# A change to a kernel

A Trainium2 kernel in raw Bass. Each change is traced through the code before it is run; then its result is given, and at the end why.

## The kernel

This version passes the check below. Parts that the changes do not touch are left out, as marked.

~~~python
from contextlib import ExitStack
import concourse.bass as bass
from concourse import mybir
F32 = mybir.dt.float32
F32R = mybir.dt.float32r
F16 = mybir.dt.float16
BF16 = mybir.dt.bfloat16
ALU = mybir.AluOpType
ACT = mybir.ActivationFunctionType
AX_X = mybir.AxisListType.X
P = 128
EPS = 1e-5
def decoder_layer(nc, x, ctx_in, wq, wk, wv, wo, cols, bv, bo, wg, w1, b1, w2, b2, out):
    B, S, D = x.shape
    E, _, F = w1.shape
    H = 16
    DH = D // H
    C = D // P
    HC = H // C
    HQ = HC // 2
    FC = F // P
    PAIR = 2
    BLK = 4
    NPAIR = B // PAIR
    NBLK = B // BLK
    TOK = BLK * S
    VW = DH + 1
    QUADS = PAIR * C * 2
    UNITS = PAIR * C
    SC = 4
    SLOTS = FC + BLK
    STEPS = SC * SLOTS
    RING = 4
    PIECES = 4
    PW = C * F // PIECES
    assert S == P and C == 2 and DH == 16 and TOK == 512 and E == 2 * SC
    with ExitStack() as ctx:
        def sb(name, shape, dt=F32):
            return ctx.enter_context(nc.sbuf_tensor(name, shape, dt))
        def sem(name):
            return ctx.enter_context(nc.semaphore(name))
        ident = sb("ident", [P, P])
        head_mask = sb("head_mask", [P, HC])
# ... lines 44 to 55 left out
        wg_hi = sb("wg_hi", [P, C, P], F32R)
        wg_lo = sb("wg_lo", [P, C, P], F32R)
        b1_all = sb("b1_all", [P, E * FC])
        b2_raw = sb("b2_raw", [E, D])
        b2_hi = sb("b2_hi", [E, D], F32R)
        b2_lo = sb("b2_lo", [E, D], F32R)
# ... lines 62 to 64 left out
        ctx_sb = sb("ctx_sb", [P, PAIR, D])
        x_bo = sb("x_bo", [P, PAIR, D])
        xt_hi = sb("xt_hi", [P, C, PAIR * S], F32R)
        xt_lo = sb("xt_lo", [P, C, PAIR * S], F32R)
# ... lines 69 to 79 stand in the diff
        v_lo = sb("v_lo", [P, PAIR, H, VW], BF16)
        neg_max = sb("neg_max", [P, QUADS, HQ])
        probs = sb("probs", [P, 2, 2, HQ, S])
        pt_hi = sb("pt_hi", [P, 2, HQ, S], F16)
# ... lines 84 to 89 left out
        spare = sb("spare", [P, 5])
        var_eps = sb("var_eps", [P, 3, BLK])
        rstd = sb("rstd", [P, 3, BLK])
        y1t = sb("y1t", [P, C, PAIR, S])
        ctx_t = sb("ctx_t", [P, C, PAIR, S])
        exp_k = sb("exp_k", [P, C, PAIR, S])
        exp_uk = sb("exp_uk", [P, C, PAIR, S])
        inc_a = sb("inc_a", [P, C, PAIR, S])
        inc_b = sb("inc_b", [P, C, PAIR, S])
        x2 = sb("x2", [P, BLK, D])
        x2t_hi = sb("x2t_hi", [P, C, TOK], F32R)
        x2t_lo = sb("x2t_lo", [P, C, TOK], F32R)
        logits = sb("logits", [P, BLK, E])
        route_exps = sb("route_exps", [P, BLK, E])
        route_max = sb("route_max", [P, BLK])
        route_sum = sb("route_sum", [P, BLK])
        route_inv = sb("route_inv", [P, BLK])
        gate = sb("gate", [P, BLK, E])
        w1_raw = sb("w1_raw", [P, C * F])
        w2_raw = sb("w2_raw", [P, C * F])
        w1_hi = sb("w1_hi", [P, C * F], F32R)
        w1_lo = sb("w1_lo", [P, C * F], F32R)
        w2_hi = sb("w2_hi", [P, C * F], F32R)
# ... lines 113 to 116 left out
        acc = sb("acc", [P, BLK, D])
        w1h = w1_hi[:].rearrange("p (c f) -> p c f", c=C)
        w1l = w1_lo[:].rearrange("p (c f) -> p c f", c=C)
        w2h = w2_hi[:].rearrange("p (c d) -> p c d", c=FC)
        w2l = w2_lo[:].rearrange("p (c d) -> p c d", c=FC)
# ... lines 122 to 131 stand in the diff
        def by_chunk(t):
            return t[:].rearrange("p (c n) -> p c n", c=C)
        def by_head(t):
            return t[:].rearrange("p (h t) -> p h t", h=HQ)
        def by_tile(t):
            return t[:].rearrange("p (j d) -> p j d", j=PAIR)
# ... lines 138 to 158 left out
        k_rest_ready = sem("k_rest_ready")
        kd_ready = sem("kd_ready")
        v_step = sem("v_step")
        scores_ps = sem("scores_ps")
# ... lines 163 to 185 left out
        xa_step = sem("xa_step")
        mix_a_ready = sem("mix_a_ready")
        mix_ready = sem("mix_ready")
        x2_ps = sem("x2_ps")
        ln2_step = sem("ln2_step")
        ln2_eps = sem("ln2_eps")
        ln2_rstd = sem("ln2_rstd")
        x2_ready = sem("x2_ready")
        x2t_ps = sem("x2t_ps")
        x2t_hi_ready = sem("x2t_hi_ready")
        x2t_ready = sem("x2t_ready")
        logits_t_ps = sem("logits_t_ps")
        logits_t_ready = sem("logits_t_ready")
        logits_ps = sem("logits_ps")
        route_step = sem("route_step")
        route_exp = sem("route_exp")
        gate_ready = sem("gate_ready")
        gate_t_ps = sem("gate_t_ps")
# ... lines 204 to 210 stand in the diff
        out_ready = sem("out_ready")
        stored = sem("stored")
        w1_loaded = sem("w1_loaded")
        w2_loaded = sem("w2_loaded")
        w1_hi_ready = sem("w1_hi_ready")
        w1_ready = sem("w1_ready")
        w2_hi_ready = sem("w2_hi_ready")
        w2_ready = sem("w2_ready")
        up_done = sem("up_done")
        gelu_done = sem("gelu_done")
# ... lines 221 to 227 left out
        def _(sp):
            def load_pair(p):
                sp.wait_ge(y1_sum, p)
                sp.dma_start(x_in[:], x[bass.ds(PAIR * p, PAIR)].rearrange("j s d -> s j d")).then_inc(x_loaded, 16)
                sp.wait_ge(ctx_t_ps, p)
# ... lines 233 to 247 stand in the diff
                             w.rearrange("(c p) d -> p c d", p=P)).then_inc(proj_loaded, 16)
            sp.dma_start(bqk[:], cols[:, 0:2, :]).then_inc(consts_loaded, 16)
            sp.dma_start(wu[:], cols[:, 2:4, :]).then_inc(consts_loaded, 16)
            sp.dma_start(bv_all[:], bv.rearrange("(a d) -> a d", a=1).to_broadcast([P, D])).then_inc(consts_loaded, 16)
            sp.dma_start(bo_all[:], bo.rearrange("(a d) -> a d", a=1).to_broadcast([P, D])).then_inc(consts_loaded, 16)
            for c in range(C):
                sp.dma_start(wg_raw[:, c, :], wg[c]).then_inc(consts_loaded, 16)
            sp.dma_start(b1_all[:], b1).then_inc(consts_loaded, 16)
            sp.dma_start(b2_raw[:], b2).then_inc(consts_loaded, 16)
            sp.dma_start(ctx_sb[:], ctx_in[0:PAIR].rearrange("j s d -> s j d")).then_inc(ctx_loaded, 16)
            load_w1(0, 0)
# ... lines 259 to 277 stand in the diff
                nc.tensor.matmul(ps, hi, rhs_hi, start=first, stop=False)
                nc.tensor.matmul(ps, hi, rhs_lo, start=False, stop=False)
                return nc.tensor.matmul(ps, lo, rhs_hi, start=False, stop=last)
            def project(ps, which, c):
                for kc in range(C):
                    cols = slice(c * P, (c + 1) * P)
                    mm = product(ps, proj_hi[:, which, kc, cols], proj_lo[:, which, kc, cols],
# ... lines 285 to 292 left out
            def turn(dst, src):
                for c in range(C):
                    for j in range(PAIR):
                        mm = nc.tensor.transpose(dst[:, c, j * S:(j + 1) * S], src[:, j, c * P:(c + 1) * P], ident[:])
                return mm
            def scores(p, u):
# ... lines 299 to 301 left out
                rows = slice(j * S, (j + 1) * S)
                if u == 2:
                    pe.wait_ge(att_ready, UNITS * p + 2)
                for i in range(2):
                    if u % 2:
# ... lines 307 to 313 stand in the diff
                    pe.wait_ge(probs_ready, QUADS * p + (g + 1))
                    for h in range(HQ):
                        mm = nc.tensor.transpose(by_head(bank[2 + i])[:, h, :], probs[:, u % 2, i, h, :], ident[:])
                    mm.then_inc(pt_ps, 1)
# ... lines 318 to 336 left out
            def attend(p, s):
                if s == X_STEP:
                    pe.wait_ge(x_loaded, 16 * (p + 1))
                    turn(by_chunk(bank[0]), x_in).then_inc(xt_ps, 1)
                if s == QK_STEP:
                    pe.wait_ge(xt_ready, p + 1)
                    project(by_chunk(bank[1])[:, 0, :], 0, 0)
                    project(by_chunk(bank[1])[:, 1, :], 0, 1).then_inc(q_ps, 1)
                    project(by_chunk(bank[2])[:, 0, :], 1, 0)
                    project(by_chunk(bank[2])[:, 1, :], 1, 1).then_inc(k_ps, 1)
                if s == V_STEP:
                    project_rows(by_tile(bank[3])[:, 0, :], 2, 0)
                    project_rows(by_tile(bank[3])[:, 1, :], 2, 1).then_inc(v_ps, 1)
                if s == SCORE_STEP[0]:
                    pe.wait_ge(q_ready, p + 1)
                for u in range(UNITS):
                    if s == SCORE_STEP[u]:
                        scores(p, u)
                    if s == TURN_STEP[u]:
                        turn_probs(p, u)
                    if s == VALUE_STEP[u]:
                        weigh_values(p, u)
                if s == ATT_STEP:
                    pe.wait_ge(att_ready, UNITS * (p + 1))
                    turn(by_chunk(bank[2]), att).then_inc(att_t_ps, 1)
                if s == WO_STEP:
                    pe.wait_ge(att_t_ready, p + 1)
                    project_rows(by_tile(bank[3])[:, 0, :], 3, 0)
                    project_rows(by_tile(bank[3])[:, 1, :], 3, 1).then_inc(wo_ps, 1)
                if s == CTX_STEP:
                    pe.wait_ge(ctx_loaded, 16 * (p + 1))
                    turn(by_chunk(bank[1]), ctx_sb).then_inc(ctx_t_ps, 1)
                if s == Y1_STEP:
                    pe.wait_ge(y1_ready, p + 1)
                    turn(by_chunk(bank[0]), y1).then_inc(y1t_ps, 1)
                if s == BACK_STEP:
                    pe.wait_ge(mix_ready, p + 1)
                    for j in range(PAIR):
# ... lines 375 to 404 stand in the diff
                if c >= 2:
                    pe.wait_ge(gelu_done, FC * n + (c - 1))
                cols = slice(c * P, (c + 1) * P)
                for kc in range(C):
                    mm = product(up_ps[c % 2][:], w1h[:, kc, cols], w1l[:, kc, cols],
                                 x2t_hi[:, kc, :], x2t_lo[:, kc, :], kc == 0, kc == C - 1)
                mm.then_inc(up_done, 1)
            def down(n, t):
                if t == 0:
                    pe.wait_ge(w2_ready, PIECES * (n + 1))
                if t >= 2:
                    pe.wait_ge(added, BLK * n + (t - 1))
                rows = slice(t * S, (t + 1) * S)
                for c in range(FC):
                    if t == 0:
                        pe.wait_ge(h_ready, FC * n + (c + 1))
                    mm = product(down_ps[t % 2][:, 0:D], h_hi[:, c, rows], h_lo[:, c, rows],
                                 w2h[:, c, :], w2l[:, c, :], c == 0, c == FC - 1)
                mm.then_inc(down_done, 1)
# ... lines 424 to 445 stand in the diff
                for t in range(BLK):
                    down(e + (NBLK - 1) * E, t)
        @block.scalar
        def _(act):
            def split_hi(dst, src, i):
                cols = slice(i * PW, (i + 1) * PW)
                return nc.scalar.activation(dst[:, cols], src[:, cols], ACT.Copy)
            def attend(p, s):
                if s == X_STEP:
                    act.wait_ge(xt_ps, p + 1)
                    nc.scalar.activation(xt_hi[:], by_chunk(bank[0]), ACT.Copy).then_inc(xt_hi_ready, 1)
                if s == QK_STEP:
                    act.wait_ge(q_ps, p + 1)
                    for dst in (q_all, q_hi):
                        for c in range(C):
                            a = nc.scalar.activation(dst[:, c, :], by_chunk(bank[1])[:, c, :], ACT.Identity,
# ... lines 462 to 468 stand in the diff
                    a.then_inc(k_hi_ready, 1)
                for u in range(UNITS):
                    if s == EXP_STEP[u]:
                        for i in range(2):
                            act.wait_ge(shifted, QUADS * p + (2 * u + i + 1))
                            nc.scalar.activation(probs[:, u % 2, i], probs[:, u % 2, i], ACT.Exp).then_inc(probs_ready, 1)
# ... lines 475 to 487 left out
                if s == XEXP_STEP:
                    act.wait_ge(y1t_ps, p + 1)
                    k = by_cjt(bank[0])
                    nc.scalar.activation(y1t[:], k, ACT.Copy)
                    nc.scalar.activation(exp_k[:], k, ACT.Exp)
                    nc.scalar.activation(inc_b[:, :, :, 2:S], k[:, :, :, 1:S - 1], ACT.Exp, scale=-1.0)
# ... lines 494 to 509 stand in the diff
            def hidden(n, e, c):
                act.wait_ge(up_done, FC * n + (c + 1))
# ... lines 512 to 524 stand in the diff
                if i == 0:
                    act.wait_ge(w1_loaded, 16 * (n + 1))
                    if not isinstance(n, int):
                        act.wait_ge(up_done, FC * n)
                split_hi(w1_hi, w1_raw, i).then_inc(w1_hi_ready, 1)
# ... lines 530 to 535 left out
            nc.scalar.activation(wg_hi[:, :, 0:E], wg_raw[:], ACT.Copy).then_inc(act_setup, 1)
            act.wait_ge(proj_loaded, 16 * 4)
            for i in range(4):
                nc.scalar.activation(proj_hi[:, i], w2_raw[:].rearrange("p (i c d) -> p i c d", i=4, c=C)[:, i],
                                     ACT.Copy).then_inc(proj_hi_ready, 1)
# ... lines 541 to 562 stand in the diff
                    hidden(e + (NBLK - 1) * E, e, c)
                for i in range(PIECES):
                    split_w1(e + ((NBLK - 1) * E + 1), i)
# ... lines 566 to 568 left out
        def _(dve):
            def low(dst, src, hi):
                return nc.vector.tensor_tensor(dst, src, hi.bitcast(F32), ALU.subtract)
            def norm(src, dst, which, tiles, step, eps_done, base, summed=None):
                for j in range(tiles):
                    i = nc.vector.bn_stats(stats[:, j, :], src[j])
                i.then_inc(step, 1)
                dve.wait_ge(step, 2 * base + 1)
                nc.vector.tensor_copy(spare[:, which:which + 1], stats[:, 0, 1:2])
                for j in range(tiles):
                    i = nc.vector.bn_aggr(moments[:, which, j, :], stats[:, j, :])
                i.then_inc(step, 1)
                dve.wait_ge(step, 2 * base + 2)
                dve.wait_ge(eps_done, base + 1)
                for j in range(tiles):
                    i = nc.vector.tensor_scalar(dst[j], src[j], moments[:, which, j, 0:1], rstd[:, which, j:j + 1],
                                                ALU.subtract, ALU.mult)
                return i
# ... lines 587 to 598 stand in the diff
                if s == QK_STEP:
# ... lines 600 to 615 stand in the diff
                    nc.vector.tensor_tensor(heads(v_all), heads(v_all), v_hi[:, :, :, 0:DH], ALU.subtract).then_inc(v_step, 1)
                    dve.wait_ge(v_step, 5 * p + 3)
                    nc.vector.tensor_copy(v_mid[:, :, :, 0:DH], heads(v_all)).then_inc(v_step, 1)
                    dve.wait_ge(v_step, 5 * p + 4)
                    nc.vector.tensor_tensor(v_lo[:, :, :, 0:DH], heads(v_all), v_mid[:, :, :, 0:DH], ALU.subtract).then_inc(v_step, 1)
# ... lines 621 to 662 left out
                if s == REC_STEP:
# ... lines 664 to 667 left out
                    dve.wait_ge(xa_step, 6 * p + 1)
                    for i, (state, inc) in enumerate(((scan_a, inc_a), (scan_b, inc_b))):
                        for c in range(C):
                            for j in range(PAIR):
                                o = nc.vector.tensor_tensor_scan(state[:, c, j, :], decay_row[:, i, c, :], inc[:, c, j, :],
                                                                 0.0, ALU.mult, ALU.add)
# ... lines 674 to 680 stand in the diff
                    dve.wait_ge(xa_step, 6 * p + 5)
# ... lines 682 to 728 stand in the diff
                    hidden_lo(n, c)
            def finish(b):
                dve.wait_ge(added, BLK * E * (b + 1))
                tiles = [acc[:, t] for t in range(BLK)]
                norm(tiles, tiles, 2, BLK, ln3_step, ln3_rstd, b).then_inc(out_ready, 1)
# ... lines 734 to 752 left out
            low(b2_lo[:], b2_raw[:], b2_hi[:]).then_inc(dve_setup, 1)
            for i in range(PIECES):
                dve.wait_ge(proj_hi_ready, i + 1)
                low(proj_lo[:, i], w2_raw[:].rearrange("p (i c d) -> p i c d", i=4, c=C)[:, i], proj_hi[:, i])\
# ... lines 757 to 786 stand in the diff
        @block.gpsimd
        def _(pool):
            def root(which, tiles, step, eps_done, rstd_done, base):
                pool.wait_ge(step, 2 * base + 2)
                nc.gpsimd.tensor_tensor(var_eps[:, which, 0:tiles], moments[:, which, 0:tiles, 1], eps_row[:, 0:tiles],
                                        ALU.add).then_inc(eps_done, 1)
# ... lines 793 to 795 left out
            def attend(p, s):
                if s == X_STEP:
                    pool.wait_ge(x_loaded, 16 * (p + 1))
                    for j in range(PAIR):
                        i = nc.gpsimd.tensor_tensor(x_bo[:, j], x_in[:, j], bo_all[:], ALU.add)
                    i.then_inc(x_bo_ready, 1)
                if s == WO_STEP:
                    root(0, PAIR, ln1_step, ln1_eps, ln1_rstd, p)
# ... lines 804 to 810 stand in the diff
                cols = slice(i * PW, (i + 1) * PW)
                return nc.gpsimd.tensor_tensor(dst[:, cols], src[:, cols], hi[:, cols].bitcast(F32), ALU.subtract)
            def split_w2(n, i):
                pool.wait_ge(w2_hi_ready, PIECES * n + (i + 1))
                low(w2_lo, w2_raw, w2_hi, i).then_inc(w2_ready, 1)
            def split_w1(n, i):
                pool.wait_ge(w1_hi_ready, PIECES * n + (i + 1))
                low(w1_lo, w1_raw, w1_hi, i).then_inc(w1_ready, 1)
# ... lines 819 to 827 left out
            nc.gpsimd.affine_select(out=head_mask[:], in_=head_mask[:], compare_op=ALU.is_ge, fill=0.0,
                                    base=0, pattern=[[-DH, HC]], channel_multiplier=1).then_inc(masks_made, 1)
            pool.wait_ge(masks_made, 5)
            nc.gpsimd.affine_select(out=head_mask[:], in_=head_mask[:], compare_op=ALU.is_ge, fill=0.0,
                                    base=DH - 1, pattern=[[DH, HC]], channel_multiplier=-1).then_inc(masks_made, 1)
# ... lines 833 to 851 stand in the diff
                    split_w2(e + (NBLK - 1) * E, i)
                for i in range(PIECES):
                    split_w1(e + ((NBLK - 1) * E + 1), i)
# ... lines 855 to 867 stand in the diff
    import numpy as _np
    import concourse.bacc as _bacc
    from concourse.bass_utils import run_bass_kernel_spmd as _run
    a = {k.replace("L0_", ""): _np.asarray(v) for k, v in inputs.items()}
    D = a["x"].shape[2]
    E, F = a["ffn_b1"].shape
# ... lines 874 to 892 left out
~~~

## The check

Each version is built for the chip and then run in the instruction-level simulator with its race detector on. The run must end, and the outputs must be finite and agree with the reference within bounds. A version can fail by a data race, a semaphore race, a deadlock, NaN or inf, wrong values, a read of memory that it has not written, or a refusal by the build. The simulator fills memory that was never written with NaN and refuses most reads of bytes that still belong to an earlier tile. The race detector takes semaphore waits and drains, with what follows from them, as order. Queue order serves between TensorE's matmuls and transposes, except in the row-tile case below; on another engine it does not order a compute instruction's write after an earlier compute instruction's read, whatever the distance. It also counts as data races, when nothing orders them, two engines on one PSUM bank and 32-partition quadrant, reads included; two matmuls from different row tiles of one tiling mode into one bank and quadrant; and two Pool instructions in which different Q7 cores both read or both write the same 16 partitions, the cores being counted from each operand's start partition. A wait on an engine's compute instruction covers its earlier compute instructions. Most reads of SBUF or PSUM bytes last written under another tensor's name are refused, padding included.

## Change 1, to the kernel above

~~~diff
--- before.py
+++ after.py
@@ -69,11 +69,9 @@
         q_all = sb("q_all", [P, C, PAIR * S])
         q_hi = sb("q_hi", [P, C, PAIR * S], F32R)
         q_lo = sb("q_lo", [P, C, PAIR * S], F32R)
-        k_all = sb("k_all", [P, C, PAIR * S])
+        k_both = sb("k_both", [P, 2, C, PAIR * S])
         k_hi = sb("k_hi", [P, C, PAIR * S], F32R)
-        k_rest = sb("k_rest", [P, C, PAIR * S])
-        kd_hi = sb("kd_hi", [P, PAIR, HC, S], F32R)
-        kd_lo = sb("kd_lo", [P, PAIR, HC, S], F32R)
+        kd = sb("kd", [P, 2, PAIR, HC, S], F32R)
         v_all = sb("v_all", [P, PAIR, D])
         v_hi = sb("v_hi", [P, PAIR, H, VW], BF16)
         v_mid = sb("v_mid", [P, PAIR, H, VW], BF16)
@@ -122,10 +120,8 @@
         gt_hi = xt_hi[:].rearrange("p c n -> p (c n)")[0:E]
         gt_lo = xt_lo[:].rearrange("p c n -> p (c n)")[0:E]
         logits_t = exp_uk[:].rearrange("p c j t -> p (c j t)")
-        scan_a = exp_k
-        scan_b = k_rest[:].rearrange("p c (j t) -> p c j t", j=PAIR)
-        mix = q_all[:].rearrange("p c (j t) -> p c j t", j=PAIR)
-        mix_a = k_all[:].rearrange("p c (j t) -> p c j t", j=PAIR)
+        scan_a, scan_b = inc_a, inc_b
+        mix = exp_k[:]
         up_ps = [ctx.enter_context(nc.psum_tensor(f"up_ps{i}", [P, TOK], F32)) for i in range(2)]
         down_ps = [ctx.enter_context(nc.psum_tensor(f"down_ps{i}", [P, 512], F32)) for i in range(2)]
         bank = [ctx.enter_context(nc.psum_tensor(f"bank{i}", [P, 512], F32)) for i in range(4)]
@@ -204,7 +200,8 @@
         gate_hi_ready = sem("gate_hi_ready")
         gate_t_ready = sem("gate_t_ready")
         b2_ps = sem("b2_ps")
-        acc_ready = sem("acc_ready")
+        acc_free = sem("acc_free")
+        x2_biased = sem("x2_biased")
         ln3_step = sem("ln3_step")
         ln3_eps = sem("ln3_eps")
         ln3_rstd = sem("ln3_rstd")
@@ -233,15 +230,19 @@
                 sp.dma_start(ctx_sb[:], ctx_in[bass.ds(PAIR * p, PAIR)].rearrange("j s d -> s j d")).then_inc(ctx_loaded, 16)
             def load_w1(e, n):
                 sp.wait_ge(w1_ready, PIECES * n)
-                sp.dma_start(w1_raw[:].rearrange("p (c f) -> p c f", c=C),
-                             w1[bass.ds(e, 1)].rearrange("a (c p) f -> p (a c) f", p=P)).then_inc(w1_loaded, 16)
+                w = w1[e] if isinstance(e, int) else w1[bass.ds(e, 1)].rearrange("a r f -> (a r) f")
+                sp.dma_start(w1_raw[:].rearrange("p (c f) -> p c f", c=C), w.rearrange("(c p) f -> p c f", p=P))\
+                    .then_inc(w1_loaded, 16)
             def load_w2(e, n):
                 sp.wait_ge(w2_ready, PIECES * n)
-                sp.dma_start(w2_raw[:].rearrange("p (c d) -> p c d", c=FC),
-                             w2[bass.ds(e, 1)].rearrange("a (c p) d -> p (a c) d", p=P)).then_inc(w2_loaded, 16)
+                w = w2[e] if isinstance(e, int) else w2[bass.ds(e, 1)].rearrange("a r d -> (a r) d")
+                sp.dma_start(w2_raw[:].rearrange("p (c d) -> p c d", c=FC), w.rearrange("(c p) d -> p c d", p=P))\
+                    .then_inc(w2_loaded, 16)
             def store(b):
                 sp.wait_ge(out_ready, b + 1)
                 sp.dma_start(out[bass.ds(BLK * b, BLK)].rearrange("j s d -> s j d"), acc[:]).then_inc(stored, 16)
+                sp.wait_ge(stored, 16 * (b + 1))
+                sp.sem_inc(acc_free, 1)
             sp.dma_start(x_in[:], x[0:PAIR].rearrange("j s d -> s j d")).then_inc(x_loaded, 16)
             for i, w in enumerate((wq, wk, wv, wo)):
                 sp.dma_start(w2_raw[:].rearrange("p (i c d) -> p i c d", i=4, c=C)[:, i],
@@ -259,19 +260,18 @@
             sp.wait_ge(proj_ready, PIECES)
             load_w2(0, 0)
             load_pair(1)
+            sp.sem_inc(acc_free, 1)
             with sp.Fori(0, NBLK - 1) as b:
-                with sp.Fori(0, E // SC) as half:
-                    load_pair(2 * b + half + 2)
-                    for k in range(SC):
-                        after = half * SC + (k + 1) if k < SC - 1 else half * -SC + SC
-                        load_w1(after, b * E + half * SC + (k + 1))
-                        load_w2(after, b * E + half * SC + (k + 1))
+                for e in range(E):
+                    if e % SC == 0:
+                        load_pair(2 * b + (e // SC + 2))
+                    load_w1((e + 1) % E, b * E + (e + 1))
+                    load_w2((e + 1) % E, b * E + (e + 1))
                 store(b)
             with sp.Fori(0, E - 1) as e:
                 load_w1(e + 1, e + ((NBLK - 1) * E + 1))
                 load_w2(e + 1, e + ((NBLK - 1) * E + 1))
             store(NBLK - 1)
-            sp.wait_ge(stored, 16 * NBLK)
         @block.tensor
         def _(pe):
             def product(ps, hi, lo, rhs_hi, rhs_lo, first=True, last=True):
@@ -307,7 +307,7 @@
                         pe.wait_ge(shifted, QUADS * p + (2 * u - 1 + i))
                     heads = slice(i * HQ, (i + 1) * HQ)
                     product(by_head(bank[i]), q_hi[:, c, rows], q_lo[:, c, rows],
-                            kd_hi[:, j, heads, :], kd_lo[:, j, heads, :]).then_inc(scores_ps, 1)
+                            kd[:, 0, j, heads, :], kd[:, 1, j, heads, :]).then_inc(scores_ps, 1)
             def turn_probs(p, u):
                 for i in range(2):
                     g = 2 * u + i
@@ -375,30 +375,35 @@
                         for c in range(C):
                             mm = nc.tensor.transpose(by_tile(bank[2])[:, j, c * P:(c + 1) * P], mix[:, c, j, :], ident[:])
                     mm.then_inc(x2_ps, 1)
-            def route(b):
-                pe.wait_ge(x2_ready, 2 * (b + 1))
-                for c in range(C):
+            def route(b, part):
+                if part == 0:
+                    pe.wait_ge(x2_ready, 2 * (b + 1))
+                    for c in range(C):
+                        for t in range(BLK):
+                            mm = nc.tensor.transpose(bank[c][:, t * S:(t + 1) * S], x2[:, t, c * P:(c + 1) * P], ident[:])
+                        mm.then_inc(x2t_ps, 1)
+                if part == 1:
+                    pe.wait_ge(x2t_ready, C * (b + 1))
+                    for kc in range(C):
+                        mm = product(bank[2][:], wg_hi[:, kc, :], wg_lo[:, kc, :],
+                                     x2t_hi[:, kc, :], x2t_lo[:, kc, :], kc == 0, kc == C - 1)
+                    mm.then_inc(logits_t_ps, 1)
+                if part == 2:
+                    pe.wait_ge(logits_t_ready, b + 1)
                     for t in range(BLK):
-                        mm = nc.tensor.transpose(bank[c][:, t * S:(t + 1) * S], x2[:, t, c * P:(c + 1) * P], ident[:])
-                    mm.then_inc(x2t_ps, 1)
-                pe.wait_ge(x2t_ready, C * (b + 1))
-                for kc in range(C):
-                    mm = product(bank[2][:], wg_hi[:, kc, :], wg_lo[:, kc, :],
-                                 x2t_hi[:, kc, :], x2t_lo[:, kc, :], kc == 0, kc == C - 1)
-                mm.then_inc(logits_t_ps, 1)
-                pe.wait_ge(logits_t_ready, b + 1)
-                for t in range(BLK):
-                    mm = nc.tensor.transpose(bank[3][:, t * P:(t + 1) * P], logits_t[:, t * S:(t + 1) * S], ident[:])
-                mm.then_inc(logits_ps, 1)
-                pe.wait_ge(gate_ready, b + 1)
-                for t in range(BLK):
-                    mm = nc.tensor.transpose(bank[2][0:E, t * S:(t + 1) * S], gate[:, t, :], ident[:])
-                mm.then_inc(gate_t_ps, 1)
-                pe.wait_ge(gate_t_ready, b + 1)
-                for t in range(BLK):
-                    rows = slice(t * S, (t + 1) * S)
-                    mm = product(by_tile(bank[t // 2])[:, t % 2, :], gt_hi[:, rows], gt_lo[:, rows], b2_hi[:], b2_lo[:])
-                mm.then_inc(b2_ps, 1)
+                        mm = nc.tensor.transpose(bank[3][:, t * P:(t + 1) * P], logits_t[:, t * S:(t + 1) * S], ident[:])
+                    mm.then_inc(logits_ps, 1)
+                if part == 3:
+                    pe.wait_ge(gate_ready, b + 1)
+                    for t in range(BLK):
+                        mm = nc.tensor.transpose(bank[2][0:E, t * S:(t + 1) * S], gate[:, t, :], ident[:])
+                    mm.then_inc(gate_t_ps, 1)
+                if part == 4:
+                    pe.wait_ge(gate_t_ready, b + 1)
+                    for t in range(BLK):
+                        rows = slice(t * S, (t + 1) * S)
+                        mm = product(by_tile(bank[t // 2])[:, t % 2, :], gt_hi[:, rows], gt_lo[:, rows], b2_hi[:], b2_lo[:])
+                    mm.then_inc(b2_ps, 1)
             def up(n, c):
                 if c == 0:
                     pe.wait_ge(w1_ready, PIECES * (n + 1))
@@ -424,22 +429,25 @@
             pe.wait_ge(masks_made, MASKS)
             pe.wait_ge(proj_ready, PIECES)
             pe.wait_ge(dve_setup, DVE_SETUP)
-            with pe.Fori(0, 2) as p:
-                for s in range(STEPS):
-                    attend(p, s)
-            route(0)
+            for p, s in ALONE:
+                attend(p, s)
+            for part in range(ROUTE_PARTS):
+                route(0, part)
             with pe.Fori(0, NBLK - 1) as b:
-                with pe.Fori(0, E // SC) as half:
-                    for k in range(SC):
-                        for c in range(FC):
-                            up(b * E + half * SC + k, c)
-                            if k == 0 and c == 0:
-                                pe.wait_ge(acc_ready, b + 1)
-                            attend(2 * b + half + 2, k * SLOTS + c)
-                        for t in range(BLK):
-                            down(b * E + half * SC + k, t)
-                            attend(2 * b + half + 2, k * SLOTS + FC + t)
-                route(b + 1)
+                for e in range(E):
+                    half, k = divmod(e, SC)
+                    for c in range(FC):
+                        up(b * E + e, c)
+                        if (e, c) == (0, 0):
+                            pe.wait_ge(x2_biased, b + 1)
+                        attend(2 * b + (half + 2), k * SLOTS + c)
+                    if e == E - 1:
+                        route(b + 1, 0)
+                    for t in range(BLK):
+                        down(b * E + e, t)
+                        attend(2 * b + (half + 2), k * SLOTS + FC + t)
+                        if e == E - 1:
+                            route(b + 1, t + 1)
             with pe.Fori(0, E) as e:
                 for c in range(FC):
                     up(e + (NBLK - 1) * E, c)
@@ -462,7 +470,7 @@
                                                      bias=bq_scaled[:, c:c + 1], scale=DH ** -0.5)
                     a.then_inc(q_hi_ready, 1)
                     act.wait_ge(k_ps, p + 1)
-                    for dst in (k_all, k_hi):
+                    for dst in (k_both[:, 0], k_hi):
                         for c in range(C):
                             a = nc.scalar.activation(dst[:, c, :], by_chunk(bank[2])[:, c, :], ACT.Identity,
                                                      bias=bqk[:, 1, c:c + 1])
@@ -494,16 +502,20 @@
                     for c in range(C):
                         a = nc.scalar.activation(exp_uk[:, c], k[:, c], ACT.Exp, bias=wu[:, 1, c:c + 1])
                     a.then_inc(exps_ready, 1)
-            def route(b):
-                for c in range(C):
-                    act.wait_ge(x2t_ps, C * b + (c + 1))
-                    nc.scalar.activation(x2t_hi[:, c, :], bank[c][:], ACT.Copy).then_inc(x2t_hi_ready, 1)
-                act.wait_ge(logits_t_ps, b + 1)
-                nc.scalar.activation(logits_t, bank[2][:], ACT.Copy).then_inc(logits_t_ready, 1)
-                act.wait_ge(route_step, 4 * b + 2)
-                nc.scalar.activation(route_exps[:], logits[:], ACT.Exp).then_inc(route_exp, 1)
-                act.wait_ge(gate_t_ps, b + 1)
-                nc.scalar.activation(gt_hi, bank[2][0:E, :], ACT.Copy).then_inc(gate_hi_ready, 1)
+            def route(b, part):
+                if part == 0:
+                    for c in range(C):
+                        act.wait_ge(x2t_ps, C * b + (c + 1))
+                        nc.scalar.activation(x2t_hi[:, c, :], bank[c][:], ACT.Copy).then_inc(x2t_hi_ready, 1)
+                if part == 1:
+                    act.wait_ge(logits_t_ps, b + 1)
+                    nc.scalar.activation(logits_t, bank[2][:], ACT.Copy).then_inc(logits_t_ready, 1)
+                if part == 2:
+                    act.wait_ge(route_step, 4 * b + 2)
+                    nc.scalar.activation(route_exps[:], logits[:], ACT.Exp).then_inc(route_exp, 1)
+                if part == 3:
+                    act.wait_ge(gate_t_ps, b + 1)
+                    nc.scalar.activation(gt_hi, bank[2][0:E, :], ACT.Copy).then_inc(gate_hi_ready, 1)
             def hidden_hi(n, c):
                 act.wait_ge(gelu_done, FC * n + (c + 1))
                 nc.scalar.activation(h_hi[:, c, :], h_all[:, c % RING, :], ACT.Copy).then_inc(h_hi_ready, 1)
@@ -512,13 +524,9 @@
                 if c >= RING:
                     act.wait_ge(h_ready, FC * n + (c - RING + 1))
                 nc.scalar.activation(h_all[:, c % RING, :], up_ps[c % 2][:], ACT.Gelu_apprx_tanh,
-                                     bias=b1_all[:, bass.ds(e * FC + c, 1)]).then_inc(gelu_done, 1)
+                                     bias=b1_all[:, e * FC + c:e * FC + c + 1] if isinstance(e, int) else b1_all[:, bass.ds(e * FC + c, 1)]).then_inc(gelu_done, 1)
                 if c > 0:
                     hidden_hi(n, c - 1)
-                if c < PIECES:
-                    if c == 0:
-                        act.wait_ge(w2_loaded, 16 * (n + 1))
-                    split_hi(w2_hi, w2_raw, c).then_inc(w2_hi_ready, 1)
                 if c == FC - 1:
                     hidden_hi(n, c)
             def split_w1(n, i):
@@ -541,22 +549,23 @@
             for i in range(PIECES):
                 split_w1(0, i)
             act.wait_ge(act_setup, 3)
-            with act.Fori(0, 2) as p:
-                for s in range(STEPS):
-                    attend(p, s)
-            route(0)
-            nc.scalar.activation(spare[:, 4:5], spare[:, 3:4], ACT.Gelu_apprx_tanh)
+            for p, s in ALONE:
+                attend(p, s)
+            for part in range(ROUTE_PARTS):
+                route(0, part)
             with act.Fori(0, NBLK - 1) as b:
-                with act.Fori(0, E // SC) as half:
-                    for k in range(SC):
-                        n = b * E + half * SC + k
-                        for c in range(FC):
-                            hidden(n, half * SC + k, c)
-                            attend(2 * b + half + 2, k * SLOTS + c)
-                        for t in range(BLK):
-                            split_w1(b * E + half * SC + (k + 1), t)
-                            attend(2 * b + half + 2, k * SLOTS + FC + t)
-                route(b + 1)
+                for e in range(E):
+                    half, k = divmod(e, SC)
+                    for c in range(FC):
+                        hidden(b * E + e, e, c)
+                        attend(2 * b + (half + 2), k * SLOTS + c)
+                    if e == E - 1:
+                        route(b + 1, 0)
+                    for t in range(BLK):
+                        split_w1(b * E + (e + 1), t)
+                        attend(2 * b + (half + 2), k * SLOTS + FC + t)
+                        if e == E - 1:
+                            route(b + 1, t + 1)
             nc.scalar.activation(spare[:, 4:5], spare[:, 3:4], ACT.Gelu_apprx_tanh)
             with act.Fori(0, E - 1) as e:
                 for c in range(FC):
@@ -587,12 +596,13 @@
             def diagonal(p, c):
                 if c > 0:
                     dve.wait_ge(scores_ps, QUADS * p + 2 * PAIR * c)
-                for dst, src in ((kd_hi, k_all), (kd_lo, k_rest)):
-                    for h in range(HC):
-                        i = nc.vector.tensor_scalar(dst[:, :, h, :], src[:, c, :].rearrange("p (j t) -> p j t", j=PAIR),
-                                                    head_mask[:, h:h + 1], None, ALU.mult)
+                for h in range(HC):
+                    i = nc.vector.tensor_scalar(kd[:, :, :, h, :], k_both[:, :, c, :].rearrange("p a (j t) -> p a j t", j=PAIR),
+                                                head_mask[:, h:h + 1], None, ALU.mult)
                 i.then_inc(kd_ready, 1)
-            def attend(p, s):
+            def heads(t):
+                return t[:].rearrange("p j (h e) -> p j h e", h=H)
+            def attend(p, half, s):
                 if s == X_STEP:
                     dve.wait_ge(xt_hi_ready, p + 1)
                     low(xt_lo[:], by_chunk(bank[0]), xt_hi[:]).then_inc(xt_ready, 1)
@@ -600,16 +610,15 @@
                     dve.wait_ge(q_hi_ready, p + 1)
                     low(q_lo[:], q_all[:], q_hi[:]).then_inc(q_ready, 1)
                     dve.wait_ge(k_hi_ready, p + 1)
-                    low(k_rest[:], k_all[:], k_hi[:]).then_inc(k_rest_ready, 1)
+                    low(k_both[:, 1], k_both[:, 0], k_hi[:]).then_inc(k_rest_ready, 1)
                     dve.wait_ge(k_rest_ready, p + 1)
                     diagonal(p, 0)
                 if s == V_STEP:
-                    def heads(t):
-                        return t[:].rearrange("p j (h e) -> p j h e", h=H)
                     dve.wait_ge(v_ps, p + 1)
                     for j in range(PAIR):
                         i = nc.vector.tensor_tensor(v_all[:, j], by_tile(bank[3])[:, j], bv_all[:], ALU.add)
                     i.then_inc(v_step, 1)
+                if s == VSPLIT_STEP:
                     dve.wait_ge(v_step, 5 * p + 1)
                     nc.vector.tensor_copy(v_hi[:, :, :, 0:DH], heads(v_all)).then_inc(v_step, 1)
                     dve.wait_ge(v_step, 5 * p + 2)
@@ -674,7 +683,7 @@
                         o.then_inc(xa_step, 1)
                     flat = mix.rearrange("p c j t -> p (c j) t")
                     dve.wait_ge(xa_step, 6 * p + 3)
-                    nc.vector.tensor_tensor(mix, ctx_t[:], scan_b, ALU.mult).then_inc(xa_step, 1)
+                    nc.vector.tensor_tensor(mix, ctx_t[:], scan_b[:], ALU.mult).then_inc(xa_step, 1)
                     dve.wait_ge(xa_step, 6 * p + 4)
                     nc.vector.tensor_tensor(flat, flat, ramp[:].rearrange("p (a t) -> p a t", a=1).to_broadcast([P, C * PAIR, S]),
                                             ALU.add).then_inc(xa_step, 1)
@@ -682,47 +691,54 @@
                     nc.vector.tensor_tensor(mix, mix, exp_uk[:], ALU.mult).then_inc(xa_step, 1)
                     dve.wait_ge(xa_step, 6 * p + 6)
                     dve.wait_ge(mix_a_ready, p + 1)
-                    nc.vector.tensor_tensor(mix, mix, mix_a, ALU.add).then_inc(mix_ready, 1)
+                    nc.vector.tensor_tensor(mix, mix, y1t[:], ALU.add).then_inc(mix_ready, 1)
                 if s == BACK_STEP:
                     dve.wait_ge(x2_ps, p + 1)
-                    norm([by_tile(bank[2])[:, j] for j in range(PAIR)], x2_tiles(p), 1, PAIR, ln2_step, ln2_rstd, p)\
+                    norm([by_tile(bank[2])[:, j] for j in range(PAIR)], [x2[:, PAIR * half + j] for j in range(PAIR)], 1, PAIR, ln2_step, ln2_rstd, p)\
                         .then_inc(x2_ready, 1)
-            half_of = {}
-            def x2_tiles(p):
-                return [x2[:, bass.ds(PAIR * half_of["pair"] + j, 1), :].rearrange("p a d -> p (a d)") for j in range(PAIR)]
-            def route(b):
-                for c in range(C):
-                    dve.wait_ge(x2t_hi_ready, C * b + (c + 1))
-                    low(x2t_lo[:, c, :], bank[c][:], x2t_hi[:, c, :]).then_inc(x2t_ready, 1)
-                dve.wait_ge(logits_ps, b + 1)
-                lg = bank[3][:].rearrange("p (t e) -> p t e", t=BLK)[:, :, 0:E]
-                def over_experts(v):
-                    return v[:].rearrange("p (t a) -> p t a", a=1).to_broadcast([P, BLK, E])
-                nc.vector.tensor_reduce(route_max[:], lg, AX_X, ALU.max, negate=True).then_inc(route_step, 1)
-                dve.wait_ge(route_step, 4 * b + 1)
-                nc.vector.tensor_tensor(logits[:], lg, over_experts(route_max), ALU.add).then_inc(route_step, 1)
-                dve.wait_ge(route_exp, b + 1)
-                nc.vector.tensor_reduce(route_sum[:], route_exps[:], AX_X, ALU.add).then_inc(route_step, 1)
-                dve.wait_ge(route_step, 4 * b + 3)
-                nc.vector.reciprocal(route_inv[:], route_sum[:]).then_inc(route_step, 1)
-                dve.wait_ge(route_step, 4 * b + 4)
-                nc.vector.tensor_tensor(gate[:], route_exps[:], over_experts(route_inv), ALU.mult).then_inc(gate_ready, 1)
-                dve.wait_ge(gate_hi_ready, b + 1)
-                low(gt_lo, bank[2][0:E, :], gt_hi).then_inc(gate_t_ready, 1)
-                dve.wait_ge(b2_ps, b + 1)
-                dve.wait_ge(stored, 16 * b)
-                for i in range(2):
-                    o = nc.vector.tensor_tensor(acc[:, 2 * i:2 * i + 2, :], by_tile(bank[i]), x2[:, 2 * i:2 * i + 2, :], ALU.add)
-                o.then_inc(acc_ready, 1)
+            def over_experts(v):
+                return v[:].rearrange("p (t a) -> p t a", a=1).to_broadcast([P, BLK, E])
+            def route(b, part):
+                if part == 0:
+                    for c in range(C):
+                        dve.wait_ge(x2t_hi_ready, C * b + (c + 1))
+                        low(x2t_lo[:, c, :], bank[c][:], x2t_hi[:, c, :]).then_inc(x2t_ready, 1)
+                if part == 2:
+                    dve.wait_ge(logits_ps, b + 1)
+                    lg = bank[3][:].rearrange("p (t e) -> p t e", t=BLK)[:, :, 0:E]
+                    nc.vector.tensor_reduce(route_max[:], lg, AX_X, ALU.max, negate=True).then_inc(route_step, 1)
+                    dve.wait_ge(route_step, 4 * b + 1)
+                    nc.vector.tensor_tensor(logits[:], lg, over_experts(route_max), ALU.add).then_inc(route_step, 1)
+                    dve.wait_ge(route_exp, b + 1)
+                    nc.vector.tensor_reduce(route_sum[:], route_exps[:], AX_X, ALU.add).then_inc(route_step, 1)
+                    dve.wait_ge(route_step, 4 * b + 3)
+                    nc.vector.reciprocal(route_inv[:], route_sum[:]).then_inc(route_step, 1)
+                if part == 3:
+                    dve.wait_ge(route_step, 4 * b + 4)
+                    nc.vector.tensor_tensor(gate[:], route_exps[:], over_experts(route_inv), ALU.mult).then_inc(gate_ready, 1)
+                    dve.wait_ge(gate_hi_ready, b + 1)
+                    low(gt_lo, bank[2][0:E, :], gt_hi).then_inc(gate_t_ready, 1)
+                if part == 4:
+                    dve.wait_ge(b2_ps, b + 1)
+                    for i in range(2):
+                        pair = x2[:, 2 * i:2 * i + 2, :]
+                        o = nc.vector.tensor_tensor(pair, by_tile(bank[i]), pair, ALU.add)
+                    o.then_inc(x2_biased, 1)
             def hidden_lo(n, c):
                 dve.wait_ge(h_hi_ready, FC * n + (c + 1))
                 low(h_lo[:, c, :], h_all[:, c % RING, :], h_hi[:, c, :]).then_inc(h_ready, 1)
-            def add_expert(n, e, t):
+            def add_expert(n, e, t, first=False):
                 dve.wait_ge(down_done, BLK * n + (t + 1))
-                nc.vector.scalar_tensor_tensor(out=acc[:, t, :], in0=down_ps[t % 2][:, 0:D],
-                                               scalar=gate[:, t, bass.ds(e, 1)], in1=acc[:, t, :],
+                weight = gate[:, t, e:e + 1] if isinstance(e, int) else gate[:, t, bass.ds(e, 1)]
+                nc.vector.scalar_tensor_tensor(out=acc[:, t, :], in0=down_ps[t % 2][:, 0:D], scalar=weight,
+                                               in1=x2[:, t, :] if first else acc[:, t, :],
                                                op0=ALU.mult, op1=ALU.add).then_inc(added, 1)
             def expert_up(n, c):
+                if c < PIECES:
+                    if c == 0:
+                        dve.wait_ge(w2_loaded, 16 * (n + 1))
+                    cols = slice(c * PW, (c + 1) * PW)
+                    nc.vector.tensor_copy(w2_hi[:, cols], w2_raw[:, cols]).then_inc(w2_hi_ready, 1)
                 if c > 0:
                     hidden_lo(n, c - 1)
                 if c == FC - 1:
@@ -757,30 +773,39 @@
                     .then_inc(proj_ready, 1)
             dve.wait_ge(masks_made, MASKS)
             dve.wait_ge(dve_setup, DVE_SETUP)
-            with dve.Fori(0, 2) as p:
-                half_of["pair"] = p
-                for s in range(STEPS):
-                    attend(p, s)
-            route(0)
+            for p, s in ALONE:
+                attend(p, p, s)
+            for part in range(ROUTE_PARTS):
+                route(0, part)
             with dve.Fori(0, NBLK - 1) as b:
-                with dve.Fori(0, E // SC) as half:
-                    half_of["pair"] = half
-                    for k in range(SC):
-                        n = b * E + half * SC + k
-                        for c in range(FC):
-                            expert_up(n, c)
-                            attend(2 * b + half + 2, k * SLOTS + c)
-                        for t in range(BLK):
-                            if k == 0 and t == 0:
-                                dve.wait_ge(acc_ready, b + 1)
-                            add_expert(n, half * SC + k, t)
-                            attend(2 * b + half + 2, k * SLOTS + FC + t)
+                dve.wait_ge(x2_biased, b + 1)
+                for e in range(E):
+                    half, k = divmod(e, SC)
+                    for c in range(FC):
+                        expert_up(b * E + e, c)
+                        attend(2 * b + (half + 2), half, k * SLOTS + c)
+                    if e == 0:
+                        dve.wait_ge(acc_free, b + 1)
+                    if e == E - 1:
+                        route(b + 1, 0)
+                    for t in range(BLK):
+                        add_expert(b * E + e, e, t, e == 0)
+                        attend(2 * b + (half + 2), half, k * SLOTS + FC + t)
+                        if e == E - 1:
+                            if t + 1 < ROUTE_PARTS - 2:
+                                route(b + 1, t + 1)
                 finish(b)
-                route(b + 1)
-            with dve.Fori(0, E) as e:
+                route(b + 1, ROUTE_PARTS - 2)
+                route(b + 1, ROUTE_PARTS - 1)
+            for c in range(FC):
+                expert_up((NBLK - 1) * E, c)
+            dve.wait_ge(x2_biased, NBLK)
+            dve.wait_ge(acc_free, NBLK)
+            for t in range(BLK):
+                add_expert((NBLK - 1) * E, 0, t, True)
+            with dve.Fori(1, E) as e:
                 for c in range(FC):
                     expert_up(e + (NBLK - 1) * E, c)
-                dve.wait_ge(acc_ready, NBLK)
                 for t in range(BLK):
                     add_expert(e + (NBLK - 1) * E, e, t)
             finish(NBLK - 1)
@@ -804,7 +829,7 @@
                 if s == REC_STEP:
                     pool.wait_ge(xa_step, 6 * p + 2)
                     pool.wait_ge(exps_ready, p + 1)
-                    nc.gpsimd.tensor_tensor(mix_a, y1t[:], scan_a[:], ALU.add).then_inc(mix_a_ready, 1)
+                    nc.gpsimd.tensor_tensor(y1t[:], y1t[:], scan_a[:], ALU.add).then_inc(mix_a_ready, 1)
                 if s == BACK_STEP:
                     root(1, PAIR, ln2_step, ln2_eps, ln2_rstd, p)
             def low(dst, src, hi, i):
@@ -833,19 +858,18 @@
             pool.wait_ge(consts_loaded, 16 * CONSTS)
             for i in range(PIECES):
                 split_w1(0, i)
-            with pool.Fori(0, 2) as p:
-                for s in range(STEPS):
-                    attend(p, s)
+            for p, s in ALONE:
+                attend(p, s)
             with pool.Fori(0, NBLK - 1) as b:
-                with pool.Fori(0, E // SC) as half:
-                    for k in range(SC):
-                        for c in range(FC):
-                            if c < PIECES:
-                                split_w2(b * E + half * SC + k, c)
-                            attend(2 * b + half + 2, k * SLOTS + c)
-                        for t in range(BLK):
-                            split_w1(b * E + half * SC + (k + 1), t)
-                            attend(2 * b + half + 2, k * SLOTS + FC + t)
+                for e in range(E):
+                    half, k = divmod(e, SC)
+                    for c in range(FC):
+                        if c < PIECES:
+                            split_w2(b * E + e, c)
+                        attend(2 * b + (half + 2), k * SLOTS + c)
+                    for t in range(BLK):
+                        split_w1(b * E + (e + 1), t)
+                        attend(2 * b + (half + 2), k * SLOTS + FC + t)
                 finish(b)
             with pool.Fori(0, E - 1) as e:
                 for i in range(PIECES):
@@ -855,13 +879,16 @@
             for i in range(PIECES):
                 split_w2(NBLK * E - 1, i)
             finish(NBLK - 1)
-X_STEP, QK_STEP, V_STEP = 0, 1, 2
-SCORE_STEP = [6, 7, 16, 17]
+X_STEP, QK_STEP, V_STEP, VSPLIT_STEP = 0, 2, 3, 8
+SCORE_STEP = [6, 7, 18, 19]
 EXP_STEP = [8, 9, 20, 21]
 TURN_STEP = [10, 12, 22, 24]
-VALUE_STEP = [11, 13, 23, 25]
-ATT_STEP, WO_STEP, CTX_STEP, Y1_STEP = 27, 28, 29, 30
-XEXP_STEP, REC_STEP, BACK_STEP = 32, 33, 37
+VALUE_STEP = [11, 14, 23, 26]
+ATT_STEP, CTX_STEP, WO_STEP, Y1_STEP = 28, 29, 30, 33
+XEXP_STEP, REC_STEP, BACK_STEP = 33, 34, 40
+LAST_STEP = BACK_STEP
+ALONE = [(0, s) for s in range(LAST_STEP + 1)] + [(1, s) for s in range(LAST_STEP + 1)]
+ROUTE_PARTS = 5
 MASKS = 6
 DVE_SETUP = 4
 def kernel(**inputs):
~~~

### Trace

1. The hunks in order.
 - `k_all` and `k_rest` become `k_both[:, 0]` and `k_both[:, 1]`; `kd_hi` and `kd_lo` become `kd`.
 - `scan_a, scan_b` now alias `inc_a, inc_b`, and `mix` aliases `exp_k`; `mix_a` is gone.
 - `acc_ready` becomes `acc_free` and `x2_biased`.
 - SP: static weight slices; `store` waits for its own DMA and increments `acc_free`; the expert loop is unrolled over `e`.
 - TensorE: `kd` indices; `route` split into parts 0 to 4 and interleaved with `down` at `e == E - 1`.
 - ScalarE: `k_both`, split `route`, the `w2_hi` split removed, a static bias slice, an unrolled loop.
 - VectorE: merged `diagonal`, `VSPLIT_STEP`, `mix` plus `y1t`, split `route`, the bias added into `x2`, the first expert reading `x2`, the `w2_hi` copy added, the loop unrolled with some route parts moved ahead of `finish` and parts 3 and 4 kept behind it.
 - Pool: `y1t` updated in place, loop unrolled.
 - Step constants, `ALONE`, `ROUTE_PARTS = 5`.

2. `k_both` and `kd`. ScalarE writes `k_both[:, 0]`, then `a.then_inc(k_hi_ready, 1)`. VectorE waits for it, writes `k_both[:, 1]`, increments `k_rest_ready` and waits `p + 1` before `diagonal(p, 0)`. So both halves are written before the first product. Each operand is partition plus `a, j, t`, of shape 2 x 2 x 128 on both sides. For c = 1, `dve.wait_ge(scores_ps, QUADS * p + 2 * PAIR * c)` asks for 8p + 4: the four products of units 0 and 1 have then read `kd`. This closes.

3. In-place scans. Does `state = inc` damage the input? Each scan writes element t from element t of `inc` and a running state, so the recurrence keeps its meaning. Columns 0 and 1 of `inc_b` are outside the printed ScalarE write `2:S`; their writer is left out. If they are constant zeros, the scan with initial 0.0 writes zeros back. No fault can be shown from the printed lines.

4. `mix = exp_k`. The old scan already overwrote `exp_k` after `xa_step` 6p + 1, and the new first write of `mix` comes later, after `dve.wait_ge(xa_step, 6 * p + 3)`. Pool adds `scan_a` into `y1t` after 6p + 2, and VectorE's final add waits `mix_a_ready`. ScalarE's next writes of `y1t` and `exp_k` follow `y1t_ps` p + 2. TensorE issues that turn after its wait on `mix_ready` p + 1 and the transposes that read `mix`, and its matmuls complete in program order. This closes.

5. `w2_hi` now comes from VectorE. Could the copy for n overwrite bytes still read by `down(n - 1)`? VectorE has already passed `dve.wait_ge(down_done, BLK * n + (t + 1))` for expert n - 1 with t = 3, which covers all its products. Pool's reads of the previous pieces precede `w2_ready`, which SP awaits before the load that yields `w2_loaded`. Writing an F32R copy from SBUF is an ordinary VectorE copy. This closes.

6. `x2` and `acc`. Route part 4 adds the bias into `x2` after `b2_ps`, later than the TensorE transposes of part 0. The next trip waits `x2_biased` b + 1 before expert 0 reads it. `acc_free` starts with one increment from SP and gains one after each completed store, so trip b waits b + 1. `norm` at BACK in expert 3 waits on later VectorE statistics, which cover the earlier `x2` reads by expert 0. This closes.

7. The interleaved route. Is every attend step finished before route part 0? `w2_raw` holds four projections of C x D columns, 2048 in all; this agrees with C * F for F = 1024, taken as FC = 8. Then SLOTS = 12 and the last expert of a half covers steps 36 to 47. BACK_STEP 40 falls at c = 4, before `route(b + 1, 0)`. In the first trip, `x2_ready` therefore reaches the required 4 ahead of part 0.

8. First loop trip, b = 0, e = 7, n = 7, on TensorE. The lines are `down(b * E + e, t)`, `attend(...)`, then `route(b + 1, t + 1)` for every t:
 - t = 0: down 0, route part 1.
 - t = 1: down 1, route part 2.
 - t = 2: down 2, route part 3.
 - t = 3: down 3, route part 4.
 Part 3 for block 1 begins with `pe.wait_ge(gate_ready, b + 1)`, here a wait for 2. It precedes down 3.

9. The same trip on VectorE. The guard is `if t + 1 < ROUTE_PARTS - 2`, that is t + 1 < 3:
 - t = 0: add 0, part 1 (empty).
 - t = 1: add 1, part 2.
 - t = 2: add 2, with no part 3, since 3 < 3 is false.
 - t = 3: add 3.
 Then come `finish(b)`, `route(b + 1, ROUTE_PARTS - 2)` (part 3) and part 4.
 Add 3 waits `down_done` at 4 * 7 + 4 = 32.

10. Can `gate_ready` reach 2 without add 3? Its increment is in VectorE's part 3: `nc.vector.tensor_tensor(gate[:], ...).then_inc(gate_ready, 1)`. The ALONE route gave 1. The second increment sits behind add 3 and `finish(0)`, whose wait is `added` at 4 * 8 * 1 = 32. `down_done` gains one per `down`, so after down 2 it is 31. TensorE holds at `gate_ready >= 2` before down 3; VectorE holds at `down_done >= 32` before part 3.

11. Could another queue break the cycle? The Trainium skill gives each engine one instruction stream, and a wait holds that stream. ScalarE's part 3 waits `gate_t_ps`, which TensorE raises only after its own part 3. Pool's `finish` follows VectorE's LN3 steps. SP waits for output or weight consumption and supplies neither semaphore. The cycle TensorE, VectorE, TensorE stands on every schedule.

12. Does the loop run? `Fori(0, NBLK - 1)` has at least one trip for B of 8 or more. B is not printed, but the loads of pairs 2b + 2 and 2b + 3 serve that case. The other engines' order also matters: parts 1 and 2 pass, since VectorE's part 2 needs only downs 0 and 1 before it, and ScalarE supplies `route_exp` at its t = 1. So the stop is precisely at part 3.

13. Remaining places. The last block waits `x2_biased` and `acc_free` at NBLK and runs expert 0 separately, which is consistent. CTX on bank 1 comes after ATT's `att_ready` wait. Nothing printed there fails before the stop.

14. The forecast is a hang in the first block trip. TensorE waits for the new gate before its fourth down-projection, while VectorE cannot form that gate until that projection is added and the block finished. No earlier race was found in the printed lines; the unprinted `inc` columns remain a far smaller risk.

Verdict before the run: it deadlocks (chance of passing: 3 in 100).

### Result

The version deadlocked.

~~~text
DeadlockException: Deadlock detected!
simulate(): machine quiescent with 18 timeline(s) still parked — deadlock:
  Core 0: PE waits for DVE, DVE waits for PE.
  The program has branches, so an instruction said to be still to come may never run.
  Core 0: PE is stuck at I-3119 (Matmult, kernel.py:399): gate_ready (Sem162) is 1 and must be
~~~

## Trying a fix

Steps 8 to 10 found this: TensorE is stuck with `gate_ready` at 1, short of the 2 for block 1; the message is cut before its wanted value. Moving TensorE's part 3 alone would expose ScalarE's `gate_t_ps` wait ahead of `split_w1` piece 3, which Pool needs before `finish(b)`; both queues need VectorE's order.

~~~diff
--- before.py
+++ after.py
@@ -447,6 +447,8 @@
                         down(b * E + e, t)
                         attend(2 * b + (half + 2), k * SLOTS + FC + t)
-                        if e == E - 1:
+                        if e == E - 1 and t + 1 < ROUTE_PARTS - 2:
                             route(b + 1, t + 1)
+                route(b + 1, ROUTE_PARTS - 2)
+                route(b + 1, ROUTE_PARTS - 1)
             with pe.Fori(0, E) as e:
                 for c in range(FC):
@@ -565,6 +567,7 @@
                         split_w1(b * E + (e + 1), t)
                         attend(2 * b + (half + 2), k * SLOTS + FC + t)
-                        if e == E - 1:
+                        if e == E - 1 and t + 1 < ROUTE_PARTS - 2:
                             route(b + 1, t + 1)
+                route(b + 1, ROUTE_PARTS - 2)
             nc.scalar.activation(spare[:, 4:5], spare[:, 3:4], ACT.Gelu_apprx_tanh)
             with act.Fori(0, E - 1) as e:
~~~

Down 3 and the last `w1_hi` piece now precede the waits for the new gate, so add 3, Pool's `finish` and VectorE's part 3 can follow. The `added` wait in VectorE's `finish` still orders the last gate reads before the overwrite. ScalarE's part 4 is empty and needs no call. Each semaphore keeps its count. The remaining risk is a race or a wait in the later trips or the last block, which the stop had hidden; none shows in the printed lines. Chance of passing: 80 in 100.

The patched version passed the check.

The run confirms the forecast for the whole check; the patched version was not run on a chip. The patch cures the fault: the cycle is gone, and no wait was added or dropped. It gives up the place of TensorE's part 3 ahead of the last `down`, and of ScalarE's part 3 ahead of the last `split_w1` piece; TensorE's part 4 already stood after the last `down`. The ScalarE hunk was not tested alone. VectorE's part 3 could instead stand before `finish(b)`, behind a wait on `added`, with TensorE's still after its last `down`; that order was not run.

## Why change 1 failed

The rule is that no engine may wait for a result which its peer forms only after work that the waiting engine issues later. It comes from the code, with the Trainium skill's overview of the architecture: each engine has its own instruction stream and synchronises through semaphores. The waits form a true cycle, so a chip would hang too (not run). The earlier kernel ran the whole `route(b + 1)` after the experts on TensorE, ScalarE and VectorE alike.

The trace in hindsight. The forecast was right, and steps 8 to 10 decided it. Step 7 took FC = 8 by inference; the hang does not need it. Step 3 rested on left-out lines for the first columns of `inc_b`, and step 12 on an unprinted B; the deadlock settles that the loop runs. The patched version keeps the in-place scans, so the step 3 doubt is no failure there. Step 11 looked for a queue that could break the cycle; it did not ask what ScalarE's part 3 holds back, which matters once TensorE's part 3 moves.

To carry over. When a helper is split into parts and interleaved separately on several engines, write all their orders side by side for one trip and check that no part waited on by one engine stands, directly or through a third engine, behind work that the waiting engine issues only after that wait; a result deferred to protect a buffer still in use needs its consumers deferred or a second buffer.
